# A change to a kernel

A Trainium2 kernel in Tile for eight cores. Each change is traced through the code before it is run; then its result is given, and at the end why.

## The inputs

The reference program's inputs, by name, type and shape, before any split over the cores:

~~~text
x: bfloat16 [16, 256, 256]
ctx_1024: bfloat16 [16, 120, 256]
g_xattn: bfloat16 [1]
g_ffn: bfloat16 [1]
L0_xattn_pe: bfloat16 [512, 64]
L0_xattn_W_in: bfloat16 [256, 256]
L0_xattn_b_in: bfloat16 [256]
L0_xattn_g_ln: bfloat16 [256]
L0_xattn_beta_ln: bfloat16 [256]
L0_xattn_Wp1: bfloat16 [64, 320]
L0_xattn_bp1: bfloat16 [320]
L0_xattn_Wp2: bfloat16 [320, 256]
L0_xattn_bp2: bfloat16 [256]
L0_xattn_a: bfloat16 [1]
L0_xattn_g1: bfloat16 [256]
L0_xattn_be1: bfloat16 [256]
L0_xattn_W1a: bfloat16 [256, 512]
L0_xattn_b1a: bfloat16 [512]
L0_xattn_W1b: bfloat16 [512, 256]
L0_xattn_b1b: bfloat16 [256]
L0_xattn_g2: bfloat16 [256]
L0_xattn_be2: bfloat16 [256]
L0_xattn_W2a: bfloat16 [256, 512]
L0_xattn_b2a: bfloat16 [512]
L0_xattn_W2b: bfloat16 [512, 256]
L0_xattn_b2b: bfloat16 [256]
L0_ffn_Wm: bfloat16 [256, 256]
L0_ffn_bm: bfloat16 [256]
L0_ffn_expert_emb: bfloat16 [32, 16]
L0_ffn_W1: bfloat16 [16, 32, 128]
L0_ffn_b1: bfloat16 [16, 128]
L0_ffn_W2: bfloat16 [16, 128, 32]
L0_ffn_b2: bfloat16 [16, 32]
L0_ffn_Wo: bfloat16 [256, 256]
L0_ffn_bo: bfloat16 [256]
~~~

## The kernel

This version passes the check below.

~~~python
import ml_dtypes
import numpy as np
import concourse.bass as bass
import concourse.tile as tile
from concourse import mybir
FP = mybir.dt.float32
BF = mybir.dt.bfloat16
ALU = mybir.AluOpType
ACT = mybir.ActivationFunctionType
AX = mybir.AxisListType
EPS = 1e-5
S = 120
U = 182
UH = 91
def input_shard_spec():
    return {
        "x": (None, ("core_a", "core_b", "hbm"), None),
        "ctx_1024": (("core_a", "core_b", "hbm"), None, None),
    }
def _tables():
    i128 = np.eye(128, dtype=np.float32)
    j120 = np.zeros((128, 120), np.float32)
    for s in range(120):
        j120[s, 119 - s] = 1.0
    red = np.tile(np.eye(32, dtype=np.float32), (4, 1))
    band = np.zeros((128, 2, 32), np.float32)
    for u in range(U):
        for l in range(32):
            if 0 <= u - 2 * l < S:
                band[u % UH, u // UH, l] = 1.0
    rmask = np.zeros((128, 4), np.float32)
    for p in range(128):
        rmask[p, p // 32] = 1.0
    mask8 = np.zeros((128, 8), np.float32)
    sel_a = np.zeros((128, 128), np.float32)
    for p in range(128):
        rr, s, e, hg = p // 64, (p // 32) % 2, (p // 2) % 16, p % 2
        mask8[p, s * 4 + 2 * rr + hg] = 1.0
        sel_a[e, p] = 1.0
    sel_b = np.zeros((128, 128), np.float32)
    gmask = np.zeros((128, 2, 4), np.float32)
    for p in range(128):
        sel_b[p // 8, p] = 1.0
        gmask[p, p % 2, (p // 2) % 4] = 1.0
    redt = np.zeros((128, 128), np.float32)
    for d in range(32):
        redt[d, d::32] = 1.0
    parts = dict(I128=i128, J120=j120, RED=red, BAND=band.reshape(128, 64), RM=rmask, M8=mask8,
                 SA=sel_a, SB=sel_b, GM=gmask.reshape(128, 8), REDT=redt)
    offs, o = {}, 0
    for k, v in parts.items():
        offs[k] = (o, v.shape[1])
        o += v.shape[1]
    cst = np.concatenate(list(parts.values()), axis=1).astype(ml_dtypes.bfloat16)
    tt = np.zeros((8, UH, 4), np.float32)
    for r in range(8):
        for u in range(U):
            t = 64 * r - 119 + u
            tt[r, u % UH, u // UH] = max(t, 0)
            tt[r, u % UH, 2 + u // UH] = 0.5 if t >= 0 else 0.0
    return cst, offs, tt
def kernel(tc, ins, outs):
    nc = tc.nc
    out = outs[0]
    I = {k.replace("L0_", ""): v[tuple(slice(None) for _ in v.shape)] for k, v in ins.items()}
    cst_np, offs, tt_np = _tables()
    cst_d = nc.inline_tensor(cst_np, name="cst_tab")
    tt_d = nc.inline_tensor(tt_np, name="t_tab")
    one_d = nc.inline_tensor(np.ones((1, 4096), ml_dtypes.bfloat16), name="one_tab")
    hank_d = nc.dram_tensor("hank", [U, 256], BF)
    gate_a = [nc.dram_tensor(f"gate_a{i}", [128, 256], BF) for i in range(2)]
    gate_b = [nc.dram_tensor(f"gate_b{i}", [128, 256], BF) for i in range(2)]
    pid = nc.partition_id()
    V, A, G_, PE = nc.vector, nc.scalar, nc.gpsimd, nc.tensor
    with (
        tc.sbuf_pool(name="c", bufs=1) as cp,
        tc.sbuf_pool(name="w", bufs=2) as wp,
        tc.psum_pool(name="ps", bufs=1) as pp,
    ):
        ORDERED = {mybir.EngineType.PE, mybir.EngineType.Activation, mybir.EngineType.DVE}
        manual = tc.manual_schedule(engines=ORDERED | {mybir.EngineType.SP, mybir.EngineType.Pool})
        manual.__enter__()
        def big(name, dt=FP, cols=1024):
            return pp.tile([128, cols], dt, name=name, tag="big", bufs=2)
        def sm(name, dt=FP, cols=512, tag="sm"):
            return pp.tile([128, cols], dt, name=name, tag=tag, bufs=2 if tag == "sm" else 1)
        def T(shape, dt, name, **kw):
            return cp.tile(shape, dt, name=name, **kw)
        def W(shape, dt, name, tag=None, **kw):
            return wp.tile(shape, dt, name=name, tag=tag or name, **kw)
        ncst = cst_np.shape[1]
        cst = T([128, ncst], BF, "cst")
        nc.sync.dma_start(out=cst[:], in_=cst_d[:])
        C = {k: cst[:, o : o + n] for k, (o, n) in offs.items()}
        I128, J120, RED = C["I128"], C["J120"], C["RED"]
        BAND = C["BAND"].rearrange("p (a l) -> p a l", a=2)
        pe_sb = T([128, 4, 64], BF, "pe_sb")
        A.dma_start(out=pe_sb[:], in_=I["xattn_pe"].rearrange("(n p) d -> p n d", p=128))
        wp1 = T([65, 320], BF, "wp1")
        G_.dma_start(out=wp1[:64], in_=I["xattn_Wp1"])
        G_.dma_start(out=wp1[64:65], in_=I["xattn_bp1"].unsqueeze(0))
        ctx = T([S, 2, 256], BF, "ctx")
        nc.sync.dma_start(out=ctx[:], in_=I["ctx_1024"].rearrange("b s c -> s b c"))
        w_in = T([128, 2, 256], BF, "w_in")
        A.dma_start(out=w_in[:], in_=I["xattn_W_in"].rearrange("(k p) c -> p k c", p=128))
        rows = T([1, 1536], BF, "rows")
        pos = [0]
        def row(name, n, eng):
            r = rows[:, pos[0] : pos[0] + n]
            pos[0] += n
            eng.dma_start(out=r, in_=I[name].unsqueeze(0))
            return r
        b_in = row("xattn_b_in", 256, A)
        wp2 = T([128, 3, 256], BF, "wp2")
        G_.dma_start(out=wp2[:, 0:2, :], in_=I["xattn_Wp2"][0:256].rearrange("(n p) c -> p n c", p=128))
        a_bc = T([128, 1], BF, "a_bc")
        nc.sync.dma_start(out=a_bc[:], in_=I["xattn_a"].unsqueeze(0).to_broadcast([128, 1]))
        tt = T([UH, 4], FP, "tt")
        nc.sync.dma_start(out=tt[:], in_=tt_d[bass.ds(pid, 1)].squeeze(0))
        nc.sync.dma_start(out=wp2[:64, 2, :], in_=I["xattn_Wp2"][256:320])
        bp2 = row("xattn_bp2", 256, nc.sync)
        x_sb = T([128, 4, 256], BF, "x_sb")
        xv = I["x"].rearrange("b l c -> (b l) c").rearrange("(n p) c -> p n c", p=128)
        G_.dma_start(out=x_sb[:], in_=xv)
        g_bc = T([UH, 256], BF, "g_bc")
        A.dma_start(out=g_bc[:], in_=I["xattn_g_ln"].unsqueeze(0).to_broadcast([UH, 256]))
        def wload(name, k, n, eng):
            t = T([128, k, n], BF, name)
            eng.dma_start(out=t[:], in_=I[name].rearrange("(k p) c -> p k c", p=128))
            return t
        w1a = wload("xattn_W1a", 2, 512, G_)
        cols = T([128, 5, 2], BF, "cols")
        cn = {}
        def col(i, n, eng=nc.sync):
            eng.dma_start(
                out=cols[:, i, :], in_=I[n].rearrange("(k p) -> p k", p=128), allow_slow_non_contiguous=True
            )
            cn[n] = cols[:, i, :]
        bmT = T([32, 8], BF, "bmT")
        G_.dma_start(out=bmT[:], in_=I["ffn_bm"].rearrange("(h d) -> d h", d=32), allow_slow_non_contiguous=True)
        emb = T([32, 16], BF, "emb")
        G_.dma_start(out=emb[:], in_=I["ffn_expert_emb"])
        bn = T([16, 160], BF, "bn")
        G_.dma_start(out=bn[:, 0:128], in_=I["ffn_b1"])
        G_.dma_start(out=bn[:, 128:160], in_=I["ffn_b2"])
        col(4, "ffn_bm", G_)
        col(2, "xattn_g2", G_)
        col(3, "xattn_be2", G_)
        def bcast(name, eng, p=128, n=256):
            t = T([p, n], BF, name + "_bc")
            eng.dma_start(out=t[:], in_=I[name].unsqueeze(0).to_broadcast([p, n]))
            return t
        col(0, "xattn_g1")
        col(1, "xattn_be1")
        b1a = row("xattn_b1a", 512, nc.sync)
        bt4 = T([128, 64], BF, "bt4")
        for ci in range(4):
            nc.sync.dma_start(
                out=bt4[32 * ci : 32 * ci + 32, :],
                in_=I["xattn_beta_ln"][64 * ci : 64 * ci + 64].unsqueeze(0).to_broadcast([32, 64]),
            )
        w1b = wload("xattn_W1b", 4, 256, A)
        b1b_bc = bcast("xattn_b1b", nc.sync)
        b2b_bc = bcast("xattn_b2b", nc.sync)
        gx = bcast("g_xattn", nc.sync, n=1)
        gf = bcast("g_ffn", nc.sync, n=1)
        w2a = wload("xattn_W2a", 2, 512, nc.sync)
        b2a = row("xattn_b2a", 512, nc.sync)
        peT = T([65, 640], BF, "peT")
        V.memset(peT[0:64, 0:128], 0.0)
        V.memset(peT[64:65, :], 1.0)
        ones = T([128, 256], BF, "ones")
        V.memset(ones[:], 1.0)
        twos = T([1, 128], BF, "twos")
        V.memset(twos[:], 2.0)
        mhalf = T([128, 4], FP, "mhalf")
        V.memset(mhalf[:], -0.5)
        zmine = T([128, 512], BF, "zmine")
        V.memset(zmine[96:128, :], 0.0)
        def rstd(dst, var, n, p=128, mul=1.0, eps=EPS, tag=""):
            t = W([128, 4], FP, f"ve{tag}")
            V.tensor_scalar(out=t[:p, :n], in0=var, scalar1=mul, scalar2=eps, op0=ALU.mult, op1=ALU.add)
            G_.tensor_tensor(out=dst, in0=t[:p, :n], in1=mhalf[:p, :n], op=ALU.pow)
        def stats(src_of, n, p=128, tag=""):
            st = W([128, 4, 6], FP, f"st{tag}")
            mv = W([128, 4, 2], FP, f"mv{tag}")
            for t in range(n):
                V.bn_stats(out=st[:p, t, :], in_=src_of(t))
            for t in range(n):
                V.bn_aggr(out=mv[:p, t, :], in_=st[:p, t, :])
            return mv
        fbf = {n: T([128, 512], BF, n + "bf") for n in ("f1", "f2")}
        for t in fbf.values():
            G_.memset(t[:], 0.0)
        def fold(w, g, be, b, name, tag="sm"):
            wf = T([128, 2, 512], BF, name + "f")
            bp = sm(name + "bp", tag=tag)
            for k in range(2):
                V.tensor_scalar(out=wf[:, k, :], in0=w[:, k, :], scalar1=g[:, k : k + 1], scalar2=None, op0=ALU.mult)
                PE.matmul(bp[:1, :], lhsT=be[:, k : k + 1], rhs=w[:, k, :], start=(k == 0), stop=False)
            PE.matmul(bp[:1, :], lhsT=ones[0:1, 0:1], rhs=b, start=False, stop=True)
            bf = fbf[name]
            A.copy(out=bf[0:1, :], in_=bp[:1, :])
            return wf, bf
        pt = sm("pt", BF)
        for n in range(4):
            PE.transpose(out=pt[:64, 128 * n : 128 * n + 128], in_=pe_sb[:, n, :], identity=I128)
        V.tensor_copy(out=peT[0:64, 128:640], in_=pt[:64, 0:512])
        ctxT = T([128, 2, 2, S], BF, "ctxT")
        tp = sm("tp", BF, 480)
        tpv = tp[:].rearrange("p (b k s) -> p b k s", b=2, k=2)
        for b in range(2):
            for k in range(2):
                PE.transpose(out=tpv[:, b, k, :], in_=ctx[:, b, 128 * k : 128 * k + 128], identity=J120[:S, :])
        A.copy(out=ctxT[:], in_=tpv)
        stx = T([128, 4, 6], FP, "stx")
        mvx = T([128, 4, 2], FP, "mvx")
        hv = big("hv")
        hT = W([128, 3, U], BF, "hT", tag="h10", bufs=1)
        hth = W([128, 3, U], BF, "hth", tag="h11", bufs=1)
        hvs = [hv[:, 0:U], hv[:, 256 : 256 + U], hv[:, 512 : 512 + U]]
        for m in range(3):
            mm = 128 if m < 2 else 64
            PE.matmul(
                hvs[m][:mm], lhsT=wp1[:, 128 * m : 128 * m + mm], rhs=peT[:, bass.ds(pid * 64 + 9, U)],
                start=True, stop=True,
            )
        for m in range(3):
            mm = 128 if m < 2 else 64
            A.activation(out=hth[:mm, m, :], in_=hvs[m][:mm], func=ACT.Tanh, scale=0.5)
            V.scalar_tensor_tensor(
                out=hT[:mm, m, :], in0=hth[:mm, m, :], scalar=1.0, in1=hvs[m][:mm], op0=ALU.add, op1=ALU.mult
            )
            for t in ((0,), (1,), (2, 3))[m]:
                V.bn_stats(out=stx[:, t, :], in_=x_sb[:, t, :])
        for t in range(4):
            V.bn_aggr(out=mvx[:, t, :], in_=stx[:, t, :])
        ea = T([128, 1], FP, "ea")
        A.activation(out=ea[:], in_=a_bc[:], func=ACT.Exp)
        win = T([UH, 2], FP, "win")
        V.tensor_scalar(out=win[:], in0=tt[:, 0:2], scalar1=ea[:UH], scalar2=-1.0, op0=ALU.mult, op1=ALU.mult)
        A.activation(out=win[:], in_=win[:], func=ACT.Exp)
        V.tensor_tensor(out=win[:], in0=win[:], in1=tt[:, 2:4], op=ALU.mult)
        zp = sm("zp")
        zv = zp[:S].rearrange("p (b c) -> p b c", b=2)
        for b in range(2):
            for k in range(2):
                PE.matmul(zv[:, b, :], lhsT=ctxT[:, b, k, :], rhs=w_in[:, k, :], start=(k == 0), stop=False)
            PE.matmul(zv[:, b, :], lhsT=ones[0:1, :S], rhs=b_in, start=False, stop=True)
        x1 = T([128, 4, 256], FP, "x1")
        xr = x1
        xc = T([128, 4, 256], BF, "xc")
        rs1 = T([128, 4], FP, "rs1")
        rs2 = T([128, 4], FP, "rs2")
        rstd(rs2[:], mvx[:, :, 1], 4, mul=1.0 + EPS, eps=EPS * EPS)
        mvz = stats(lambda b: zv[:, b, :], 2, p=S)
        rsz = W([128, 4], FP, "rs")
        rstd(rsz[:S, :2], mvz[:S, :2, 1], 2, p=S)
        rstd(rs1[:], mvx[:, :, 1], 4)
        wh = W([UH, 2, 256], BF, "wh", tag="xT0", bufs=1)
        whg = W([UH, 2, 256], BF, "whg", tag="xT1", bufs=1)
        hp2 = sm("hp2")
        for a in range(2):
            o = hp2[:UH, 256 * a : 256 * a + 256]
            for m in range(3):
                mm = 128 if m < 2 else 64
                PE.matmul(o, lhsT=hT[:mm, m, UH * a : UH * a + UH], rhs=wp2[:mm, m, :], start=(m == 0), stop=False)
            PE.matmul(o, lhsT=twos[:, :UH], rhs=bp2, start=False, stop=True)
        for a in range(2):
            o = hp2[:UH, 256 * a : 256 * a + 256]
            V.scalar_tensor_tensor(
                out=whg[:, a, :], in0=o, scalar=win[:, a : a + 1], in1=g_bc[:], op0=ALU.mult, op1=ALU.mult
            )
            nc.sync.dma_start(out=hank_d[UH * a : UH * a + UH, :], in_=whg[:, a, :])
        for b in range(2):
            V.tensor_scalar(
                out=zmine[:S, 256 * b : 256 * b + 256], in0=zv[:, b, :], scalar1=mvz[:S, b, 0:1],
                scalar2=rsz[:S, b : b + 1], op0=ALU.subtract, op1=ALU.mult,
            )
        for a in range(2):
            A.activation(
                out=wh[:, a, :], in_=hp2[:UH, 256 * a : 256 * a + 256], func=ACT.Copy, scale=win[:, a : a + 1]
            )
        w1af, b1af = fold(w1a, cn["xattn_g1"], cn["xattn_be1"], b1a, "f1")
        zn = T([128, 8, 512], BF, "zn", tag="mk", bufs=5)
        with tc.collective(replica_groups=[list(range(8))], shared_outs=[zn[:]], sems=1) as cc:
            (recv,) = cc.sems
            cc.remote_dma_broadcast_einops(zn[:], zmine[:], remote_sem=recv, repeat="R p f -> S p R f")
            cc.wait_inc(recv, 16, acquire=[zn[:]])
        znv = zn[:].rearrange("p r (j c) -> p (r j) c", j=2)
        hk = T([S, 32, 256], BF, "hk", tag="A", bufs=1)
        for q in range(2):
            nc.sync.dma_start(
                out=hk[:, 16 * q : 16 * q + 16, :],
                in_=bass.AP(hank_d, 32 * q * 256, [[256, S], [512, 16], [1, 256]]),
            )
        hb = sm("hb", FP, 64)
        for ci in range(4):
            for a in range(2):
                PE.matmul(
                    hb[32 * ci : 32 * ci + 32, :], lhsT=BAND[:UH, a, :], rhs=wh[:, a, 64 * ci : 64 * ci + 64],
                    start=(a == 0), stop=(a == 1),
                )
        Hb = T([128, 64], FP, "Hb")
        w2b = wload("xattn_W2b", 4, 256, nc.sync)
        wm = wload("ffn_Wm", 2, 256, nc.sync)
        W1r = T([64, 16, 128], BF, "W1r")
        for r in range(2):
            nc.sync.dma_start(out=W1r[32 * r : 32 * r + 32], in_=I["ffn_W1"].rearrange("e d i -> d e i"))
        W2r = T([128, 4, 4, 32], BF, "W2r")
        for ej in range(4):
            nc.sync.dma_start(out=W2r[:, :, ej, :], in_=I["ffn_W2"][4 * ej : 4 * ej + 4].rearrange("e i d -> i e d"))
        W1s = T([128, 4, 128], BF, "W1s")
        for ej in range(4):
            nc.sync.dma_start(
                out=W1s[32 * ej : 32 * ej + 32], in_=I["ffn_W1"][4 * ej : 4 * ej + 4].rearrange("e d i -> d e i")
            )
        wo = wload("ffn_Wo", 2, 256, nc.sync)
        bo_bc = bcast("ffn_bo", nc.sync)
        def flip(src, dstT, n, tag="sm"):
            tp = sm("ft", BF, 256 * n, tag)
            tv = tp[:].rearrange("p (k t) -> p k t", k=2)
            for t in range(n):
                for k in range(2):
                    PE.transpose(
                        out=tv[:, k, 128 * t : 128 * t + 128], in_=src[:, t, 128 * k : 128 * k + 128], identity=I128
                    )
            A.copy(out=dstT, in_=tv)
        def hidden_bias(bf, alt=False):
            vs = []
            for p in range(2):
                v = sm("v") if alt else big("v", FP, 512)
                vv = v[:].rearrange("p (m t) -> p m t", m=2)
                for mi in range(2):
                    m = 2 * p + mi
                    PE.matmul(
                        vv[:, mi, :], lhsT=bf[:, 128 * m : 128 * m + 128], rhs=ones[:], start=(mi == 0), stop=False,
                        skip_group_check=True,
                    )
                vs.append(vv)
            return vs
        def hidden_mm(vs, p, xT, wf, tag=""):
            vv = vs[p]
            for mi in range(2):
                m = 2 * p + mi
                for k in range(2):
                    PE.matmul(
                        vv[:, mi, :], lhsT=wf[:, k, 128 * m : 128 * m + 128], rhs=xT[:, k, :], start=False,
                        stop=(k == 1), skip_group_check=True,
                    )
            th = W([128, 2, 256], BF, f"th{tag}")
            A.activation(out=th[:], in_=vv, func=ACT.Tanh, scale=0.5)
            return th
        def hidden_act(vs, p, th, hT_out):
            V.scalar_tensor_tensor(
                out=hT_out[:, 2 * p : 2 * p + 2], in0=th[:], scalar=1.0, in1=vs[p], op0=ALU.add, op1=ALU.mult
            )
        def hidden(vs, xT, wf, hT_out, tag=""):
            for p in range(2):
                hidden_act(vs, p, hidden_mm(vs, p, xT, wf, tag), hT_out)
        def ffn_out(hT_in, w, n=2, tag="sm"):
            o = sm("fo", tag=tag)
            for t in range(n):
                ov = o[:, 256 * t : 256 * t + 256]
                for m in range(4):
                    PE.matmul(
                        ov, lhsT=hT_in[:, m, 128 * t : 128 * t + 128], rhs=w[:, m, :], start=(m == 0), stop=(m == 3)
                    )
            return o[:].rearrange("p (t c) -> p t c", t=2)
        for t in range(4):
            V.tensor_scalar(
                out=xc[:, t, :], in0=x_sb[:, t, :], scalar1=mvx[:, t, 0:1], scalar2=rs2[:, t : t + 1],
                op0=ALU.subtract, op1=ALU.mult,
            )
        xT = [W([128, 2, 256], BF, "xT", tag=f"xT{i}", bufs=1) for i in range(2)]
        h1 = [W([128, 4, 256], BF, "h1", tag=f"h1{i}", bufs=1) for i in range(2)]
        for hf in range(2):
            flip(xc[:, 2 * hf : 2 * hf + 2, :], xT[hf][:], 2)
            if hf == 0:
                V.tensor_tensor(out=Hb[:], in0=hb[:], in1=bt4[:], op=ALU.mult)
                V.tensor_scalar(out=w1b[:], in0=w1b[:], scalar1=0.5, scalar2=None, op0=ALU.mult)
        for hf in range(2):
            hidden(hidden_bias(b1af), xT[hf], w1af, h1[hf], hf)
        tg = T([128, 2], FP, "tg")
        A.activation(out=tg[:, 0:1], in_=gx[:], func=ACT.Tanh)
        A.activation(out=tg[:, 1:2], in_=gf[:], func=ACT.Tanh)
        w2af, b2af = fold(w2a, cn["xattn_g2"], cn["xattn_be2"], b2a, "f2", tag="acc")
        er = sm("er", tag="sf")
        PE.matmul(er[:, 0:16], lhsT=C["REDT"][:32], rhs=emb[:], start=True, stop=True)
        PE.matmul(er[:, 32:40], lhsT=C["REDT"][:32], rhs=bmT[:], start=True, stop=True)
        PE.matmul(er[:, 48:64], lhsT=bn[:, 0:128], rhs=I128[:16, :16], start=True, stop=True)
        PE.matmul(er[:, 64:192], lhsT=C["SA"][:16], rhs=bn[:, 0:128], start=True, stop=True)
        PE.matmul(er[:, 192:224], lhsT=C["SB"][:16], rhs=bn[:, 128:160], start=True, stop=True)
        for t in range(4):
            V.tensor_scalar(
                out=x1[:, t, :], in0=x_sb[:, t, :], scalar1=mvx[:, t, 0:1], scalar2=rs1[:, t : t + 1],
                op0=ALU.subtract, op1=ALU.mult,
            )
        B4 = [128, 4, 256]
        V.tensor_tensor(out=x1[:], in0=x1[:], in1=b1b_bc[:].unsqueeze(1).to_broadcast(B4), op=ALU.add)
        for hf in range(2):
            V.tensor_tensor(
                out=xr[:, 2 * hf : 2 * hf + 2, :], in0=ffn_out(h1[hf], w1b), in1=x1[:, 2 * hf : 2 * hf + 2, :],
                op=ALU.add,
            )
        yp = big("yp")
        ypv = yp[:].rearrange("p (g b) -> p g b", b=16)
        for g in range(64):
            for ci in range(4):
                c = 64 * ci + g
                PE.matmul(
                    ypv[32 * ci : 32 * ci + 32, g, :], lhsT=hk[:, :, c], rhs=znv[:S, :, c], start=True, stop=True
                )
        V.tensor_scalar(out=w2b[:], in0=w2b[:], scalar1=tg[:, 0:1], scalar2=0.5, op0=ALU.mult, op1=ALU.mult)
        b2bf = T([128, 256], FP, "b2bf")
        V.tensor_scalar(out=b2bf[:], in0=b2b_bc[:], scalar1=tg[:, 0:1], scalar2=None, op0=ALU.mult)
        xb = T([128, 4, 256], FP, "xb")
        V.tensor_tensor(out=xb[:], in0=x_sb[:], in1=b2bf[:].unsqueeze(1).to_broadcast(B4), op=ALU.add)
        EB = T([128, 16, 4], BF, "EB")
        V.tensor_tensor(
            out=EB[:], in0=er[:, 0:16].unsqueeze(2).to_broadcast([128, 16, 4]),
            in1=C["RM"].unsqueeze(1).to_broadcast([128, 16, 4]), op=ALU.mult,
        )
        wmr = T([128, 2, 4, 128], BF, "wmr")
        bmc = T([128, 2], FP, "bmc")
        V.tensor_copy(out=bmc[:], in_=cn["ffn_bm"])
        bmr = T([128, 8], FP, "bmr")
        V.tensor_copy(out=bmr[:], in_=er[:, 32:40])
        b1c = T([128, 16], FP, "b1c")
        V.tensor_copy(out=b1c[:], in_=er[:, 48:64])
        B1m = T([128, 8, 128], BF, "B1m")
        V.tensor_tensor(
            out=B1m[:], in0=er[:, 64:192].unsqueeze(1).to_broadcast([128, 8, 128]),
            in1=C["M8"].unsqueeze(2).to_broadcast([128, 8, 128]), op=ALU.mult,
        )
        B2d = T([128, 2, 4, 32], BF, "B2d")
        V.tensor_tensor(
            out=B2d[:].rearrange("p a b d -> p (a b) d"), in0=er[:, 192:224].unsqueeze(1).to_broadcast([128, 8, 32]),
            in1=C["GM"].unsqueeze(2).to_broadcast([128, 8, 32]), op=ALU.mult,
        )
        for i in range(4):
            h = 4 * (i % 2) + 2 + i // 2
            G_.tensor_copy(
                out=wmr[:, :, i, :].rearrange("p k (a d) -> p k a d", a=4),
                in_=wm[:, :, 32 * h : 32 * h + 32].unsqueeze(2).to_broadcast([128, 2, 4, 32]),
            )
        Y = T([128, 16, 64], BF, "Y")
        ypt = yp[:].rearrange("p (g b) -> p b g", b=16)
        for q in range(2):
            V.tensor_tensor(
                out=Y[:, 8 * q : 8 * q + 8, :], in0=ypt[:, 8 * q : 8 * q + 8, :],
                in1=Hb[:].unsqueeze(1).to_broadcast([128, 8, 64]), op=ALU.add,
            )
        wof = T([128, 2, 256], BF, "wof")
        G_.tensor_scalar(out=wof[:], in0=wo[:], scalar1=tg[:, 1:2], scalar2=None, op0=ALU.mult)
        bof = T([128, 256], FP, "bof")
        G_.tensor_scalar(out=bof[:], in0=bo_bc[:], scalar1=tg[:, 1:2], scalar2=None, op0=ALU.mult)
        manual.__exit__(None, None, None)
        manual = tc.manual_schedule(engines=ORDERED | {mybir.EngineType.SP, mybir.EngineType.Pool})
        manual.__enter__()
        Gall = T([128, 2, 4, 2, 512], BF, "Gall", tag="A", bufs=1)
        def front(hf, F):
            tag = ("acc", "sf")[hf]
            dz = sm("dz", tag=tag)
            dzv = dz[:].rearrange("p (t c) -> p t c", t=2)
            for j in range(4):
                for ci in range(4):
                    PE.matmul(
                        dzv[32 * j : 32 * j + 32, :, 64 * ci : 64 * ci + 64],
                        lhsT=I128[:, 32 * ci : 32 * ci + 32],
                        rhs=Y[:].rearrange("p (t j) g -> p t j g", j=4)[:, 2 * hf : 2 * hf + 2, j, :],
                        start=True, stop=True,
                    )
            y = W([128, 2, 256], FP, "y")
            V.tensor_tensor(out=y[:], in0=dzv, in1=xr[:, 2 * hf : 2 * hf + 2, :], op=ALU.mult)
            yield
            mv = stats(lambda t: y[:, t, :], 2, tag=hf)
            rs = W([128, 4], FP, f"rs{hf}")
            rstd(rs[:, :2], mv[:, :2, 1], 2, tag=hf)
            x2 = W([128, 2, 256], FP, "x2")
            vv = hidden_bias(b2af, alt=hf == 1)
            yield
            yn = W([128, 2, 256], BF, "yn", tag=f"yn{hf}", bufs=1)
            for t in range(2):
                V.tensor_scalar(
                    out=yn[:, t, :], in0=y[:, t, :], scalar1=mv[:, t, 0:1], scalar2=rs[:, t : t + 1],
                    op0=ALU.subtract, op1=ALU.mult,
                )
            yT = W([128, 2, 256], BF, "yT", tag=f"xT{hf}", bufs=1)
            flip(yn, yT[:], 2, tag)
            yield
            V.scalar_tensor_tensor(
                out=x2[:], in0=y[:], scalar=tg[:, 0:1], in1=xb[:, 2 * hf : 2 * hf + 2, :], op0=ALU.mult, op1=ALU.add
            )
            h2 = W([128, 4, 256], BF, "h2", tag=f"h1{hf}", bufs=1)
            ths = [hidden_mm(vv, p, yT, w2af, hf) for p in range(2)]
            yield
            for p in range(2):
                hidden_act(vv, p, ths[p], h2)
            yield
            V.tensor_tensor(out=x2[:], in0=ffn_out(h2, w2b, tag=tag), in1=x2[:], op=ALU.add)
            yield
            mv = stats(lambda t: x2[:, t, :], 2, tag=hf)
            rs = W([128, 4], FP, f"rs{hf}")
            rstd(rs[:, :2], mv[:, :2, 1], 2, tag=hf)
            yield
            x3 = W([128, 2, 256], BF, "x3", tag=f"yn{hf}", bufs=1)
            for t in range(2):
                V.tensor_scalar(
                    out=x3[:, t, :], in0=x2[:, t, :], scalar1=mv[:, t, 0:1], scalar2=rs[:, t : t + 1],
                    op0=ALU.subtract, op1=ALU.mult,
                )
            x3T = W([128, 2, 256], BF, "x3T", tag=f"xT{hf}", bufs=1)
            flip(x3, x3T[:], 2, tag)
            yield
            tp = sm("tps", tag=tag)
            tpv = tp[:].rearrange("p (m t) -> p m t", m=2)
            for m in range(2):
                for k in range(2):
                    PE.matmul(
                        tpv[:, m, :], lhsT=wm[:, k, 128 * m : 128 * m + 128], rhs=x3T[:, k, :], start=(k == 0), stop=(k == 1)
                    )
            tT = W([128, 2, 256], BF, "tT")
            for m in range(2):
                A.activation(out=tT[:, m, :], in_=tpv[:, m, :], func=ACT.Identity, bias=bmc[:, m : m + 1])
            F.update(x2=x2, tT=tT)
            lg = sm("lg", FP, 256, tag)
            lgv = lg[:].rearrange("p (t e r m) -> p t e r m", t=2, e=16, r=4)
            for t in range(2):
                for m in range(2):
                    PE.matmul(lgv[:, t, :, :, m], lhsT=tT[:, m, 128 * t : 128 * t + 128], rhs=EB[:], start=True, stop=True)
            yield
            SH = [128, 2, 16, 8]
            def R_(shape, dt, name):
                return W(shape, dt, name, bufs=1)
            def red(dst, src, op):
                V.tensor_reduce(out=dst, in_=src.rearrange("p t e h -> p t h e"), axis=AX.X, op=op)
            def bc(s):
                return s[:].unsqueeze(2).to_broadcast(SH)
            trep = W([128, 2, 512], BF, "trep")
            def repeat(rr):
                tr = sm("tr")
                for hg in range(2):
                    o = tr[:, 256 * hg : 256 * hg + 256]
                    for k in range(2):
                        PE.matmul(o, lhsT=wmr[:, k, 2 * rr + hg, :], rhs=x3T[:, k, :], start=(k == 0), stop=(k == 1))
                return tr
            def repeat_out(rr, tr):
                for hg in range(2):
                    h = 4 * hg + 2 + rr
                    A.activation(
                        out=trep[:, rr, 256 * hg : 256 * hg + 256], in_=tr[:, 256 * hg : 256 * hg + 256],
                        func=ACT.Identity, bias=bmr[:, h : h + 1],
                    )
            F.update(trep=trep)
            lgn = lg[:].rearrange("p (t e h) -> p t e h", t=2, e=16)
            m1 = R_([128, 2, 8], FP, "m1")
            red(m1[:], lgn, ALU.max)
            d = R_(SH, FP, "d")
            V.tensor_tensor(out=d[:], in0=lgn, in1=bc(m1), op=ALU.subtract)
            tr = repeat(0)
            th = R_(SH, FP, "eth")
            A.activation(out=th[:], in_=d[:], func=ACT.Exp)
            o1 = R_(SH, BF, "o1")
            V.tensor_scalar(out=o1[:], in0=d[:], scalar1=0.0, scalar2=None, op0=ALU.is_ge)
            d2 = R_(SH, FP, "d2")
            V.scalar_tensor_tensor(out=d2[:], in0=o1[:], scalar=-1e30, in1=d[:], op0=ALU.mult, op1=ALU.add)
            GA = R_([128, 2, 128], BF, "GA")
            def onehot(s, oh):
                for t in range(2):
                    A.copy(
                        out=GA[:, t].rearrange("p (r s e g) -> p r s e g", r=2, s=2, e=16)[:, :, s],
                        in_=oh[:, t, :, 4:8].rearrange("p e (r g) -> p r e g", r=2),
                    )
            onehot(0, o1)
            yield
            m2 = R_([128, 2, 8], FP, "m2")
            red(m2[:], d2[:], ALU.max)
            o2 = R_(SH, BF, "o2")
            V.tensor_tensor(out=o2[:], in0=d2[:], in1=bc(m2), op=ALU.is_ge)
            e2 = R_([128, 2, 8], FP, "e2")
            F["exp"] = A.activation(out=e2[:], in_=m2[:], func=ACT.Exp)
            yield
            onehot(1, o2)
            z = R_([128, 2, 8], FP, "z")
            red(z[:], th[:], ALU.add)
            wt = R_([128, 2, 2, 2, 4], FP, "wt")
            zv = z[:].rearrange("p t (k r) -> p t k r", k=2)
            V.reciprocal(out=wt[:, :, :, 0].rearrange("p k t r -> p t k r"), in_=zv)
            V.tensor_tensor(
                out=wt[:, :, :, 1].rearrange("p k t r -> p t k r"), in0=e2[:].rearrange("p t (k r) -> p t k r", k=2),
                in1=wt[:, :, :, 0].rearrange("p k t r -> p t k r"), op=ALU.mult,
            )
            ga = sm("ga", BF, 256)
            for t in range(2):
                PE.transpose(out=ga[:, 128 * t : 128 * t + 128], in_=GA[:, t], identity=I128)
            yield
            repeat_out(0, tr)
            GTa = W([128, 256], BF, "GTa")
            A.copy(out=GTa[:], in_=ga[:])
            gda, gdb = gate_a[hf], gate_b[hf]
            nc.sync.dma_start(out=gda[:], in_=GTa[:])
            Gb = Gall[:, hf]
            GJb = W([128, 2, 2, 512], BF, "GJb")
            mk = []
            def onehots(j):
                mk.append(T([128, 2, 4, 512], BF, "mk", tag="mk", bufs=5))
                nc.sync.dma_start(
                    out=mk[j][:, 0].rearrange("p e t -> p (e t)"),
                    in_=bass.AP(gda, j * 8192, [[2048, 4], [0, 32], [1, 2048]]),
                )
            def rows_of(j):
                nc.sync.dma_start(
                    out=mk[j][:, 1].rearrange("p e t -> p (e t)"),
                    in_=bass.AP(gdb, 64 * 256 + j * 2048, [[0, 128], [1, 2048]]),
                )
            def gates(g):
                nc.sync.dma_start(
                    out=Gb[:, g].rearrange("p r t -> p (r t)"),
                    in_=bass.AP(gdb, g * 1024, [[4096, 4], [0, 32], [1, 1024]]),
                )
            onehots(0)
            F.update(GTa=GTa, mk=mk)
            yield
            GB = R_([128, 2, 128], BF, "GB")
            GC = R_([128, 2, 128], BF, "GC")
            gd1 = d
            gd2 = d2
            for oh, gdx, s in ((o1, gd1, 0), (o2, gd2, 1)):
                for k in range(2):
                    V.tensor_tensor(
                        out=gdx[:, :, :, 4 * k : 4 * k + 4], in0=oh[:, :, :, 4 * k : 4 * k + 4],
                        in1=wt[:, k, :, s].unsqueeze(2).to_broadcast([128, 2, 16, 4]), op=ALU.mult,
                    )
            V.tensor_tensor(
                out=GC[:].rearrange("p t (e h) -> p t e h", e=16), in0=gd1[:], in1=gd2[:], op=ALU.add
            )
            A.copy(
                out=GB[:, :, 0:64].rearrange("p t (e r) -> p t e r", e=16),
                in_=GC[:].rearrange("p t (e h) -> p t e h", e=16)[:, :, :, 0:4],
            )
            gj = R_([128, 2, 4, 2, 4], FP, "gj")
            for s, oh in enumerate((o1, o2)):
                V.tensor_reduce(
                    out=gj[:].rearrange("p t ej s r -> p (t ej) s r")[:, :, s],
                    in_=oh[:].rearrange("p t (ej eg) h -> p (t ej) h eg", ej=4)[:, :, 4:8],
                    axis=AX.X, op=ALU.add,
                )
            with nc.allow_low_precision(reason="sums of zeros and at most one 1"):
                for t in range(2):
                    V.tensor_reduce(
                        out=GB[:, t, 64:96].rearrange("p (a c) -> p a c", a=4),
                        in_=GA[:, t].rearrange("p (a ej c) -> p a c ej", a=4, ej=4), axis=AX.X, op=ALU.add,
                    )
            V.tensor_tensor(
                out=GB[:, :, 96:128].rearrange("p t (ej c) -> p t ej c", ej=4),
                in0=gj[:].rearrange("p t ej s r -> p t ej (s r)"),
                in1=wt[:, 1].rearrange("p t s r -> p t (s r)").unsqueeze(2).to_broadcast([128, 2, 4, 8]), op=ALU.mult,
            )
            yield
            gp = sm("gp", BF, 512, ("acc", "sm")[hf])
            gpv = gp[:].rearrange("p (a t) -> p a t", a=2)
            for t in range(2):
                PE.transpose(out=gpv[:, 0, 128 * t : 128 * t + 128], in_=GB[:, t], identity=I128)
                PE.transpose(out=gpv[:, 1, 128 * t : 128 * t + 128], in_=GC[:, t], identity=I128)
            GTb = W([128, 2, 256], BF, "GTb")
            A.copy(out=GTb[:], in_=gpv)
            G_.dma_start(out=gdb[:], in_=GTb[:, 0, :])
            rows_of(0)
            if hf == 0:
                onehots(1)
            gates(0)
            nc.sync.dma_start(
                out=GJb[:].rearrange("p s r t -> p (s r t)"),
                in_=bass.AP(gdb, 96 * 256, [[2048, 4], [0, 32], [1, 2048]]),
            )
            if hf == 0:
                rows_of(1)
            for g in range(1, 4):
                gates(g)
            for j in range(2 - hf, 4):
                onehots(j)
                rows_of(j)
            G_.tensor_tensor(
                out=x2[:], in0=x2[:], in1=bof[:].unsqueeze(1).to_broadcast([128, 2, 256]), op=ALU.add
            )
            F.update(GTb=GTb, Gb=Gb, GJb=GJb)
            yield
            repeat_out(1, repeat(1))
            yield
        def d1(F, k, first):
            e = 4 * (k % 4) + k // 4
            pre = big("pre")
            for r in range(2):
                PE.matmul(
                    pre[:, 512 * r : 512 * r + 512], lhsT=W1r[32 * r : 32 * r + 32, e, :],
                    rhs=F["tT"][32 * r : 32 * r + 32], start=True, stop=True,
                )
            hm = W([128, 1024], BF, "hm", bufs=HM)
            gelu = A.activation(out=hm[:], in_=pre[:], func=ACT.Gelu, bias=b1c[:, e : e + 1])
            if first:
                tc.add_manual_dep(
                    gelu.ins, first.ins.name,
                    mybir.DependencyInfo(mybir.DependencyClass.NoSync, mybir.DependencyReason.DATA),
                    reason="one activation table load",
                )
            F.setdefault("hm", []).append(hm)
        def d2_eo(F, g, between=None):
            F["M"] = []
            for r in range(2):
                eo = sm("eo")
                for ej in range(4):
                    PE.matmul(
                        eo[32 * ej : 32 * ej + 32, :], lhsT=W2r[:, g, ej, :],
                        rhs=F["hm"][4 * g + ej][:, 512 * r : 512 * r + 512], start=True, stop=True,
                    )
                M = W([128, 512], BF, "M", bufs=3)
                V.tensor_tensor(out=M[:], in0=eo[:], in1=F["Gb"][:, g, r, :], op=ALU.mult)
                F["M"].append(M)
                if between and r == 0:
                    between()
        def d2_red(F, g):
            for r in range(2):
                PE.matmul(
                    F["comb"][32 * r : 32 * r + 32, :], lhsT=RED, rhs=F["M"][r][:], start=False, stop=(g == 3),
                    skip_group_check=True,
                )
        def m1_mask(F, j):
            rr, s = j // 2, j % 2
            F["xm"] = []
            for eg in range(4):
                xm = W([128, 512], BF, "xm", bufs=6)
                eng = G_ if eg == 0 else V
                eng.tensor_tensor(out=xm[:], in0=F["trep"][:, rr, :], in1=F["mk"][j][:, 0, eg, :], op=ALU.mult)
                F["xm"].append(xm)
        def warm(ps, n):
            for _ in range(n):
                PE.matmul(ps[:], lhsT=I128, rhs=cst[:, 0:512], start=True, stop=True, skip_group_check=True)
        def m1_mm(F, j, between=None, idle=0):
            rr, s = j // 2, j % 2
            pre = sm("mpre", tag="sf")
            warm(pre, idle)
            for hg in range(2):
                PE.matmul(
                    pre[:, 256 * hg : 256 * hg + 256], lhsT=B1m[:, 4 * s + 2 * rr + hg, :], rhs=F["GTa"][:],
                    start=(hg == 0), stop=False, skip_group_check=True,
                )
            for i, eg in enumerate((1, 2, 3, 0)):
                PE.matmul(
                    pre[:], lhsT=W1s[:, eg, :], rhs=F["xm"][eg][:], start=False, stop=(i == 3), skip_group_check=True
                )
                if between and i == 1:
                    between()
            hs = W([128, 512], BF, "hs")
            A.activation(out=hs[:], in_=pre[:], func=ACT.Gelu)
            F["hs"] = hs
        def m2_mask(F, j):
            rr, s = j // 2, j % 2
            F["he"] = []
            for eg in range(4):
                he = W([128, 512], BF, "he", bufs=4)
                eng = G_ if eg == 0 else V
                eng.tensor_tensor(out=he[:], in0=F["hs"][:], in1=F["mk"][j][:, 1, eg, :], op=ALU.mult)
                F["he"].append(he)
        def m2_mm(F, j, between=None):
            rr, s = j // 2, j % 2
            eo = sm("meo")
            for i, eg in enumerate((1, 2, 3, 0)):
                PE.matmul(
                    eo[:], lhsT=W2r[:, eg].rearrange("p a d -> p (a d)"), rhs=F["he"][eg][:],
                    start=(i == 0), stop=(i == 3),
                )
                if between and i == 1:
                    between()
            M = W([128, 512], BF, "M", bufs=3)
            V.tensor_tensor(out=M[:], in0=eo[:], in1=F["GJb"][:, s, rr, :], op=ALU.mult)
            F.setdefault("MM", {})[j] = M
        def m2_red(F, j):
            rr, s = j // 2, j % 2
            PE.matmul(
                F["comb"][64 + 32 * rr : 96 + 32 * rr, :], lhsT=RED, rhs=F["MM"][j][:], start=False, stop=(s == 1),
                skip_group_check=True,
            )
        def finish_cb(F):
            cb = W([128, 2, 256], BF, "cb", bufs=1)
            A.copy(out=cb[:], in_=F["comb"][:].rearrange("p (m t) -> p m t", m=2))
            F["cb"] = cb
        def finish_mm(F):
            cb = F["cb"]
            fo = sm("fin")
            for t in range(2):
                ov = fo[:, 256 * t : 256 * t + 256]
                for m in range(2):
                    PE.matmul(ov, lhsT=cb[:, m, 128 * t : 128 * t + 128], rhs=wof[:, m, :], start=(m == 0), stop=(m == 1))
            F["fin"] = fo
        def finish(hf, F):
            fo = F["fin"]
            mine = W([128, 512], BF, "mine", bufs=1)
            V.tensor_tensor(out=mine[:], in0=fo[:], in1=F["x2"][:].rearrange("p t c -> p (t c)"), op=ALU.add)
            ev = [W([128, 8, 256], BF, "ev") for _ in range(2)]
            with tc.collective(replica_groups=[list(range(8))], shared_outs=[e[:] for e in ev], sems=2) as cc:
                for t in range(2):
                    cc.remote_dma_broadcast_einops(
                        ev[t][:], mine[:, 256 * t : 256 * t + 256], remote_sem=cc.sems[t], repeat="R p f -> S p R f"
                    )
                for t in range(2):
                    cc.wait_inc(cc.sems[t], 16, acquire=[ev[t][:]])
            for t in range(2):
                for j in range(4):
                    b = 4 * (2 * hf + t) + j
                    eng = (nc.sync, A)[j % 2] if hf else nc.sync
                    eng.dma_start(out=out[b].rearrange("(r l) c -> l r c", r=8), in_=ev[t][32 * j : 32 * j + 32])
        HM = 11
        F = [{}, {}]
        todo = [(n, k) for n in range(2) for k in range(16)]
        used = [0]
        def next_d1(cnt=1, first=None):
            for _ in range(cnt):
                if todo and "tT" in F[todo[0][0]] and 32 - len(todo) - used[0] < HM:
                    hf, k = todo.pop(0)
                    d1(F[hf], k, first)
        fr = [front(hf, F[hf]) for hf in range(2)]
        order = [0]
        for _ in range(8):
            order += [0, 1]
        order += [0, 1, 0, 0, 0, 0, 0, 1, 1, 1]
        for hf in order:
            next(fr[hf])
        manual.__exit__(None, None, None)
        manual = tc.manual_schedule(engines=ORDERED | {mybir.EngineType.SP})
        manual.__enter__()
        def unit(n):
            return F[n // 4], n % 4
        def start_comb(hf):
            f = F[hf]
            comb = pp.tile([128, 512], FP, name="comb", tag="acc", bufs=1)
            f["comb"] = comb
            for hg in range(2):
                PE.matmul(
                    comb[:, 256 * hg : 256 * hg + 256], lhsT=B2d[:, hg].rearrange("p r d -> p (r d)"),
                    rhs=f["GTb"][:, 1, :], start=(hg == 0), stop=False, skip_group_check=True,
                )
        next_d1(2, F[1]["exp"])
        m1_mask(*unit(0))
        m1_mm(*unit(0), idle=8)
        next(fr[1])
        next_d1(2)
        start_comb(0)
        m2_mask(*unit(0))
        m1_mask(*unit(1))
        next_d1(1)
        d2_eo(*unit(0))
        used[0] += 4
        next(fr[1])
        next_d1(2)
        next(fr[0])
        for n in range(8):
            if n < 7:
                m1_mm(*unit(n + 1))
            if n < 6:
                m1_mask(*unit(n + 2))
            if n == 4:
                finish_cb(F[0])
            else:
                if n > 0:
                    m2_red(*unit(n - 1))
                d2_red(*unit(n))
            next_d1(1)
            m2_mm(*unit(n))
            if n < 7:
                m2_mask(*unit(n + 1))
            next_d1(2)
            if n == 4:
                finish_mm(F[0])
                finish(0, F[0])
                start_comb(1)
                d2_red(*unit(n))
            if n in (0, 2):
                next(fr[1])
            if n < 7:
                d2_eo(*unit(n + 1))
                used[0] += 4
                next_d1(1)
            if n % 4 == 3:
                m2_red(*unit(n))
        finish_cb(F[1])
        finish_mm(F[1])
        finish(1, F[1])
        manual.__exit__(None, None, None)
~~~

## The check

Each version is built for the chip and then run in the instruction-level simulator with its race detector on. The run must end, and the outputs must be finite and agree with the reference within bounds. A version can fail by a data race, a semaphore race, a deadlock, NaN or inf, wrong values, a read of memory that it has not written, or a refusal by the build. The simulator fills memory that was never written with NaN and refuses most reads of bytes that still belong to an earlier tile. Tile gives a tile its slot at its first write; tiles of one tag take their slots in the order in which the code first writes them, while other ready work may be reordered; a deadlock over slots is found when the kernel is built. The race detector takes semaphore waits and drains, with what follows from them, as order. Queue order serves between TensorE's matmuls and transposes, except in the row-tile case below; on another engine it does not order a compute instruction's write after an earlier compute instruction's read, whatever the distance. It also counts as data races, when nothing orders them, two engines on one PSUM bank and 32-partition quadrant, reads included; two matmuls from different row tiles of one tiling mode into one bank and quadrant; and two Pool instructions in which different Q7 cores both read or both write the same 16 partitions, the cores being counted from each operand's start partition. A wait on an engine's compute instruction covers its earlier compute instructions. Most reads of SBUF or PSUM bytes last written under another tensor's name are refused, padding included.

## Change 1, to the kernel above

~~~diff
--- before.py
+++ after.py
@@ -772,8 +772,11 @@
                 )
                 if between and i == 1:
                     between()
+            F["meo"] = eo
+        def m2_out(F, j):
+            rr, s = j // 2, j % 2
             M = W([128, 512], BF, "M", bufs=3)
-            V.tensor_tensor(out=M[:], in0=eo[:], in1=F["GJb"][:, s, rr, :], op=ALU.mult)
+            V.tensor_tensor(out=M[:], in0=F["meo"][:], in1=F["GJb"][:, s, rr, :], op=ALU.mult)
             F.setdefault("MM", {})[j] = M
         def m2_red(F, j):
             rr, s = j // 2, j % 2
@@ -831,10 +834,11 @@
         manual.__enter__()
         def unit(n):
             return F[n // 4], n % 4
-        def start_comb(hf):
+        def start_comb(hf, idle=0):
             f = F[hf]
             comb = pp.tile([128, 512], FP, name="comb", tag="acc", bufs=1)
             f["comb"] = comb
+            warm(comb, idle)
             for hg in range(2):
                 PE.matmul(
                     comb[:, 256 * hg : 256 * hg + 256], lhsT=B2d[:, hg].rearrange("p r d -> p (r d)"),
@@ -843,20 +847,19 @@
         next_d1(2, F[1]["exp"])
         m1_mask(*unit(0))
         m1_mm(*unit(0), idle=8)
-        next(fr[1])
         next_d1(2)
-        start_comb(0)
         m2_mask(*unit(0))
+        start_comb(0, idle=4)
+        next_d1(1)
         m1_mask(*unit(1))
-        next_d1(1)
         d2_eo(*unit(0))
         used[0] += 4
-        next(fr[1])
+        next_d1(1)
+        next(fr[0])
         next_d1(2)
-        next(fr[0])
         for n in range(8):
             if n < 7:
-                m1_mm(*unit(n + 1))
+                m1_mm(*unit(n + 1), idle=3 * (n == 0))
             if n < 6:
                 m1_mask(*unit(n + 2))
             if n == 4:
@@ -865,22 +868,22 @@
                 if n > 0:
                     m2_red(*unit(n - 1))
                 d2_red(*unit(n))
-            next_d1(1)
+            next_d1(2)
             m2_mm(*unit(n))
             if n < 7:
                 m2_mask(*unit(n + 1))
-            next_d1(2)
+            m2_out(*unit(n))
             if n == 4:
                 finish_mm(F[0])
                 finish(0, F[0])
                 start_comb(1)
                 d2_red(*unit(n))
-            if n in (0, 2):
+            if n in (0, 1, 2, 3):
                 next(fr[1])
             if n < 7:
                 d2_eo(*unit(n + 1))
                 used[0] += 4
-                next_d1(1)
+                next_d1(2)
             if n % 4 == 3:
                 m2_red(*unit(n))
         finish_cb(F[1])
~~~

### Trace

1. The hunks in order.
 - `m2_mm` is split. The `meo` tile (PSUM tag `sm`, bufs=2) is kept in `F["meo"]`, and the new `m2_out` does the DVE multiply into `M` (bufs=3).
 - `start_comb` gains `idle`, with warm-up matmuls into `comb` (tag `acc`, bufs=1).
 - The prologue drops both `next(fr[1])` calls, puts `start_comb(0, idle=4)` after `m2_mask`, and shifts `next_d1` and `next(fr[0])`.
 - The first `m1_mm` in the loop gets `idle=3` (tag `sf`).
 - The first `next_d1(1)` becomes 2, and the `next_d1(2)` after `m2_mask` gives way to `m2_out`.
 - `next(fr[1])` runs for n in 0..3 instead of 0 and 2.
 - The last `next_d1(1)` becomes 2.

2. Generator position. The yields of `front` are: 1 after `y`, 2 after `hidden_bias`, 3 after the yT flip, 4 after `ths`, 5 after `hidden_act`, 6 after the x2 add, 7 after the second rstd, 8 after the x3T flip, 9 after `lg`, 10 after `onehot(0, o1)`, 11 after `e2`, 12 after the `ga` transposes, 13 after `onehots(0)`, 14 after `GB`, 15 after `GTb` and its loads, 16 after `repeat_out(1, repeat(1))`. The `order` list holds 1+8+6 = 15 zeros and 8+1+3 = 12 ones. The third section therefore starts with front 0 at 15 and front 1 at 12. The old code gave front 1 four steps (two in the prologue, n=0, n=2). The new code gives four at n=0..3, ending at 16, so no StopIteration arises.

3. Are names there when read? Front 1 reaches 13 at n=0 (`GTa`, `mk[0]`), 14 at n=1, 15 at n=2 (`Gb`, `GJb`, `GTb`, `mk[1..3]`) and 16 at n=3 (`trep` half 1). `m1_mask(*unit(4))` runs at n=2 and needs `mk[0][:, 0]`, set at n=0. `m2_mask(*unit(4))`, `m1_mask(*unit(5))` and `d2_eo(*unit(4))` run at n=3, after step 15. `m1_mask(*unit(6))` runs at n=4 and reads `trep[:, 1]`, written at n=3. The Python names exist in time.

4. `hm` counts. Before `d2_eo(*unit(0))` there are 2+2+1 = 5 tiles and 4 are needed. The prologue then makes 3 more, total 8, and n=0 makes 10 before `d2_eo(*unit(1))`, which needs 8. At n=3 there are 22 and `d2_eo(*unit(4))` needs 20; the total reaches 32 by n=5. Unused tiles stay under HM=11. This closes.

5. Tag `mk`, bufs=5. `zn` and front 0's four tiles fill the slots. Front 1's first takes `zn`'s, and at n=2 its other three take those of front 0's mk0, mk1 and mk2. The last reader of mk2 is `m2_mask(*unit(2))`, issued at n=1. No circular wait here.

6. Tag `sm`, two slots, across the removed `next(fr[1])`. Which `sm` tiles are alive when the third section starts? Front 1's steps 10 to 12 come last in `order`. Step 10 runs `tr = repeat(0)`, whose body is `tr = sm("tr")`, written by PE. Step 12 runs `ga = sm("ga", BF, 256)`, written by the transposes. Other front 1 tiles there use tag `sf`. Front 0's `tr` and `ga` were read in its step 13, and its `gp` uses `acc`. So the two slots belong to front 1's `tr` and `ga`.

7. Who frees them? `tr` is read only by `repeat_out(0, tr)` and `ga` only by `A.copy(out=GTa[:], in_=ga[:])`. Both come after yield 12, in step 13 of front 1. Earlier, step 13 was the `next(fr[1])` right after the first `m1_mm` (tag `sf`), before any new `sm` tile. Now step 13 is first issued at n=0, after `m2_out(*unit(0))`.

8. What asks for an `sm` slot in between? In the prologue `d2_eo(*unit(0))` runs `eo = sm("eo")` and its PE matmuls write it. Then `next(fr[0])` runs `repeat(1)` with another `sm("tr")`, and at n=0 `m2_mm` takes `sm("meo")`. `start_comb` uses `acc`, `next_d1` uses `big` and `m1_mm` uses `sf`. So the first claimant is `eo`, at its first write, with neither slot free.

9. Could the ACT reads of step 13 run earlier and break the wait? The section is opened with `tc.manual_schedule(engines=ORDERED | {mybir.EngineType.SP})`, and ORDERED names PE, Activation and DVE, so those engines keep written order. On ACT, `repeat_out(0, tr)` of front 1 stands behind front 0's `repeat_out(1, repeat(1))`, and behind the Gelu of `m1_mm(*unit(1), idle=3 * (n == 0))`. Both need PE matmuls written after the first `eo` matmul. PE cannot pass `eo`, which waits for `tr` or `ga` to be released, and that release waits for ACT. The cycle is: `eo` matmul → release of `tr`/`ga` → ACT step 13 → ACT `repeat_out(1)` of front 0 → PE `repeat(1)` → `eo` matmul.

10. Could another slot serve? `sm()` sets `bufs=2 if tag == "sm" else 1`, and both slots are counted in step 6. `big`, `sf` and `acc` are different tags. No line of the diff alters `repeat`, `ga` or `order`, so nothing breaks the cycle.

11. Remaining places. `warm(comb, 4)` writes I128 by `cst[:, 0:512]` with start=True; the first B2d matmul then has start=True, which clears the written bits over the whole bank as the Trainium skill's PSUM page states for `first_mm`. The second overwrites its columns with bits clear. The warm values do not survive. `warm(pre, 3)` before the first loop `m1_mm` works likewise.

12. `M`, bufs=3: `d2_eo` takes two, `m2_out` the third, and `d2_red` reads the pair before the next `d2_eo`. At n=3, `m2_red(3)` comes after `d2_eo(4)`, which needs only the two slots freed by `d2_red(3)`. `meo` is held only across `m2_mask`, whose DVE inputs do not depend on `m2_out`. Neither is a fault.

13. Weighing. Names, tile counts and accumulation flags hold. The certain fault is the two-slot `sm` tag: front 1's `tr` and `ga` hold both slots while the earlier-ordered `d2_eo(*unit(0))` needs one. It lies on the only order the section allows, and slot deadlocks are found while building, so the forecast is a deadlock before any simulation.

Verdict before the run: it deadlocks (chance of passing: 4 in 100).

### Result

The version deadlocked.

~~~text
concourse.bass_interp.DeadlockException: Deadlock detected!
Tile eo_1117 (needed by I-1118, InstMatmult from kernel.py::713) is waiting for a slot of tag 'sm' of pool 'ps' (bufs=2); all of that tag's slots are held by ga_1038, tr_1011.
If the tiles on a line above must be live at the same time, raise bufs= for their tag or give some of them another tag.
Core 0, ins I-1119, InstMatmult from kernel.py::713 deadlocked waiting for instruction I-1118, InstMatmult from kernel.py::713 to start in instruction I-1119
Core 0, ins I-1120, InstMatmult from kernel.py::713 deadlocked waiting for instruction I-1119, InstMatmult from kernel.py::713 to start in instruction I-1120
Core 0, ins I-1123, InstTensorTensor from kernel.py::718 deadlocked waiting for instruction I-1118, InstMatmult from kernel.py::713 to complete in instruction I-1123
Core 0, ins I-1123, InstTensorTensor from kernel.py::718 deadlocked waiting for instruction I-1119, InstMatmult from kernel.py::713 to complete in instruction I-1123
Core 0, ins I-1123, InstTensorTensor from kernel.py::718 deadlocked waiting for instruction I-1121, Inst
~~~

## Trying a fix

Steps 6 to 9 found it: `eo_1117`, needed by I-1118, waits while `ga_1038` and `tr_1011` hold both `sm` slots. Restoring the first prologue `next(fr[1])` supplies their ACT reads before `d2_eo`; dropping `n == 0` keeps four calls and the later steps' new places.

~~~diff
--- before.py
+++ after.py
@@ -848,4 +848,5 @@
         m1_mask(*unit(0))
         m1_mm(*unit(0), idle=8)
+        next(fr[1])
         next_d1(2)
         m2_mask(*unit(0))
@@ -879,5 +880,5 @@
                 start_comb(1)
                 d2_red(*unit(n))
-            if n in (0, 1, 2, 3):
+            if n in (1, 2, 3):
                 next(fr[1])
             if n < 7:
~~~

Both `sm` tiles of front 1 are now read before `eo` claims a slot, and those reads stand ahead of front 0's last `repeat_out`. Front 1 still ends at yield 16. Its `gp` and second `tr` at n=2 and n=3 follow `m2_out`, so their slots have earlier readers; its first `mk` takes `zn`'s slot as in the original. The remaining risk is a race or a second deadlock that the first one hid, in the later loads or the moved `meo` read. Chance of passing: 90 in 100.

The patched version passed the check.

The run confirms that step 13 before `eo`, with steps 14 to 16 at n=1, 2 and 3, builds and passes the check; the patched version was not run on a chip. The patch cures the fault. It gives up one part of the change, the move of step 13 to n=0. By the code, another prologue place ahead of `d2_eo(*unit(0))` would serve too. The two hunks were not tested apart.

## Why change 1 failed

A tile takes its slot at its first write. When its tag is full, that write waits for the last use of a tile already in a slot. `sm()` gives the tag `sm` two slots, and under `manual_schedule` PE and ACT keep their written order, so neither can go round the other here: the ACT reads that would free a slot stand behind ACT work that needs PE matmuls written after the waiting one. Before the change, the `next(fr[1])` right after the first `m1_mm` put the reads of front 1's `tr` and `ga` ahead of every new `sm` tile of the third section.

On a chip. The build stops while the instructions are being ordered, so no program exists and nothing reaches a chip.

The trace in hindsight. Steps 6 to 9 decided it, and they hold: the two slot holders, their readers, the first claimant and the fixed PE and ACT order. The message does not print the ACT half of the cycle, which rests on the code. Recounted: 15 and 12 generator steps, and 5, 8 and 10 `hm` tiles at the points given. The failing run stopped in the build and did not exercise the closures in steps 5, 11 and 12. The patched version retains the warm-up matmuls, the `m2_out` split and the new `next_d1` counts, so its pass supports steps 4, 11 and 12. It also keeps front 1's steps 14 to 16 at n=1, 2 and 3, where step 3 placed them, while step 13 now runs in the prologue. Its pass showed no second fault.

To carry over. When a generator step is moved later in a kernel under `manual_schedule`, list the PSUM tiles it reads. Then look for an earlier-written matmul that needs a slot of their tag while those tiles hold all of its bufs. It deadlocks if the reads that would free a slot wait, directly or through the order of their own engine, for an instruction queued behind that matmul.
